# A change to a kernel

A Trainium2 kernel in raw Bass. Each change is traced through the code before it is run; then its result is given, and at the end why.

## The inputs

From the reference program:

~~~python
kernel_name = 'mk_flamingo_gated_d4_seqx_r4_757df6'
~~~

The reference program's inputs, by name, type and shape:

~~~text
x: float32 [4, 512, 512]
itok_BxS_13_99985: int32 [4, 512]
ctx_2048: float32 [4, 512, 512]
mask_BxS2_ik0: int32 [4, 512]
g_xattn: float32 [4]
g_ffn: float32 [4]
L0_ffn_W_up: float32 [2048, 512]
L0_ffn_W_gate: float32 [2048, 512]
L0_ffn_W_down: float32 [512, 2048]
L1_xattn_Wq: float32 [512, 512]
L1_xattn_bq: float32 [512]
L1_xattn_Wkv: float32 [512, 1024]
L1_xattn_bkv: float32 [1024]
L1_xattn_Wp: float32 [512, 512]
L1_xattn_bp: float32 [512]
L1_ffn_w_gate: float32 [2048, 512]
L1_ffn_w_up: float32 [2048, 512]
L1_ffn_w_down: float32 [512, 2048]
L1_ffn_ln_weight: float32 [2048]
L2_xattn_Wq: float32 [512, 512]
L2_xattn_bq: float32 [512]
L2_xattn_Wk: float32 [512, 512]
L2_xattn_bk: float32 [512]
L2_xattn_Wv: float32 [512, 512]
L2_xattn_bv: float32 [512]
L2_xattn_Wo: float32 [512, 512]
L2_xattn_bo: float32 [512]
L2_xattn_ln_gamma: float32 [512]
L2_xattn_ln_beta: float32 [512]
L2_xattn_residual_scale: float32 []
L2_ffn_w_fc: float32 [2048, 512]
L2_ffn_w_proj: float32 [512, 2048]
L3_ffn_weight: float32 [512, 512]
L3_ffn_bias: float32 [512]
~~~

## The kernel

This version passes the check below. Parts that the changes do not touch are left out, as marked.

~~~python
from collections import namedtuple
from contextlib import ExitStack, contextmanager
import concourse.bass as bass
from concourse import mybir
ALU = mybir.AluOpType
ACT = mybir.ActivationFunctionType
F32 = mybir.dt.float32
F16 = mybir.dt.float16
I32 = mybir.dt.int32
I16 = mybir.dt.int16
AX = mybir.AxisListType
RADD = bass.bass_isa.ReduceOp.add
RMAX = bass.bass_isa.ReduceOp.max
P = 128
D = 512
DC = D // P
N = 2048
T = N // P
B = 4
GT = 512
G = N // GT
TG = GT // P
F = 2048
FC = F // P
H = 16
HD = D // H
# ... lines 27 to 29 left out
ROUND = 12582912.0
# ... lines 31 to 35 left out
class Steps:
    def __init__(self, engine, sem):
        self.engine, self.sem, self.base, self.n = engine, sem, 0, 0
    def done(self, instruction):
        self.n += 1
        instruction.then_inc(self.sem, 1)
        self.engine.wait_ge(self.sem, self.base + self.n)
    def later(self, instruction):
        self.n += 1
        instruction.then_inc(self.sem, 1)
    def catch_up(self):
        self.engine.wait_ge(self.sem, self.base + self.n)
    @contextmanager
    def loop(self, count, per):
        base, n = self.base, self.n
        with self.engine.Fori(0, count) as i:
            self.base, self.n = base + n + i * per, 0
            yield i
            assert self.n == per, self.n
        self.base, self.n = base, n + count * per
@contextmanager
def stage(k, *names):
    k.blocks += 1
    sems = [k.nc.alloc_semaphore(f"{n}_{k.blocks}") for n in names]
    with ExitStack() as ctx:
        k.stages += 1
        class Stage(namedtuple("Semaphores", names)):
            pass
        s = Stage(*sems)
        s.sb = lambda name, shape, dt: ctx.enter_context(k.nc.sbuf_tensor(f"s{k.stages}_{name}", shape, dt))
        s.block = ctx.enter_context(k.nc.Block())
        yield s
    k.nc.clear_and_free_semaphores(sems)
    k.nc.all_engine_barrier()
@contextmanager
def memory(k):
    with ExitStack() as ctx:
        k.stages += 1
        yield lambda name, shape, dt: ctx.enter_context(k.nc.sbuf_tensor(f"m{k.stages}_{name}", shape, dt))
def cols(i, n):
    return slice(i * n, (i + 1) * n)
# ... lines 77 to 115 left out
    R = 4
# ... lines 117 to 273 left out
def ternary_weights(k, w, out, scale, floor, add):
    rows, width = w.shape
    R, C = rows // P, width // P
    count = float(rows * width)
    SLAB = 2048
    S = R * width // SLAB
    with stage(k, *(f"slab{j}_loaded" for j in range(S)), "vsteps", "sum_ready", "total_ready", "slab_ready", "turned", "copied") as s:
        loaded = s[:S]
# ... lines 282 to 288 left out
        sums = s.sb("sums", [P, 1], F32)
        half = s.sb("half", [P, 2], F32)
        blocks = [(r, c) for r in range(R) for c in range(C)]
        BANK = 8
# ... lines 293 to 417 left out
        rows, width = w.shape
# ... lines 419 to 438 left out
def quantised_heads(k, src, w, bias, scale, sq=None, ints=None, parts=None):
# ... lines 440 to 448 left out
        inv = s.sb("inv", [P, H], F32)
# ... lines 450 to 526 left out
def quantised_values(k, cT, w, bias, values, sv):
    with stage(k, "bias_loaded", "vsteps", "projected", "biased", "numbers_ready", "turned", "copied") as s:
# ... lines 529 to 531 left out
        inv = s.sb("inv", [P, DC], F32)
# ... lines 533 to 558 left out
        def _(act):
            act.wait_ge(s.bias_loaded, 16)
            for n in range(DC * G):
                o, g = n // G, n % G
                act.wait_ge(s.projected, n + 1)
                act.activation(vT[:, o, cols(g, GT)], k.ps[:, n % 4, :], ACT.Identity,
                               bias=bias_c[:, o:o + 1]).then_inc(s.biased, 1)
# ... lines 566 to 583 left out
def attention_quantised(k, qT, sq, kT, values, o):
    LN255 = 5.541263545158426
    HALF = N // 2
    R = 3
    NT = H * T
    HEADS = H // R * R
    assert T % R == H % R == 1 and (NT - 4) % (2 * R) == 0
    with stage(k, "loaded0", "loaded1", "loaded2", "padded", "scored", "shift_ready", "exp_ready", "vsteps", "psteps",
               "values_ready", "turned", "half0_copied", "half1_copied", "mixed", "evacuated") as s:
        loaded = (s.loaded0, s.loaded1, s.loaded2)
        qs = s.sb("qs", [P, R, N], F16)
        ks = s.sb("ks", [P, R, N], F16)
        prob = s.sb("prob", [P, R, N], I16)
        probT = s.sb("probT", [P, R, T, P], F16)
        hv = s.sb("hv", [P, R, T, HD], F16)
        top2 = s.sb("top2", [P, 2], F32)
        ntop = s.sb("ntop", [P, 1], F32)
        shift = s.sb("shift", [P, R], F32)
        z = s.sb("z", [P, 2, NT], F32)
        sums = s.sb("sums", [P, NT], F32)
# ... lines 604 to 620 left out
        def _(pool):
# ... lines 622 to 626 left out
            def head_values(head):
                if head >= R:
                    pool.wait_ge(s.mixed, T * (head - R + 1))
                pool.tensor_copy(hv[:, head % R, :, :], values[:, :, cols(head, HD)]).then_inc(s.values_ready, 1)
# ... lines 631 to 641 left out
        def _(pe):
            def score(u, half, hb, t):
                for m in range(2):
                    j = pe.matmul(pair(u, half)[:, m, :], qs[:, hb, bass.ds(t * P, P)],
                                  ks[:, hb, cols(2 * half + m, 512)], start=True, stop=True)
                j.then_inc(s.scored, 1)
# ... lines 648 to 652 left out
            def mix(n, u, hb):
                pe.wait_ge(s.half0_copied, n + 2)
                pe.wait_ge(s.half1_copied, n + 1)
                for m in range(T):
                    j = pe.matmul(output, probT[:, u, m, :], hv[:, hb, m, :],
                                  start=(m == 0), stop=(m == T - 1))
                j.then_inc(s.mixed, 1)
# ... lines 660 to 701 left out
        def _(act):
            act.preload_act_table(ACT.Exp)
            def exp(n, u, half):
                act.activation(prob[:, u, cols(half, HALF)], pair(u, half).rearrange("p m n -> p (m n)"), ACT.Exp,
                               bias=shift[:, u:u + 1], scale=sq[:, bass.ds(n, 1)],
                               accum_out=z[:, half, bass.ds(n, 1)]).then_inc(s.exp_ready, 1)
            def copy(n, u):
                act.wait_ge(s.turned, 2 * n + 2)
                act.activation(probT[:, u, 8:16, :].rearrange("p m n -> p (m n)"), turned(1, I16),
                               ACT.Copy).then_inc(s.half1_copied, 1)
# ... lines 712 to 725 left out
        def _(dve):
# ... lines 727 to 739 left out
            def copy(n, u):
                dve.wait_ge(s.turned, 2 * n + 1)
                dve.tensor_copy(probT[:, u, 0:8, :].rearrange("p m n -> p (m n)"), turned(0, I16)
                                ).then_inc(s.half0_copied, 1)
# ... lines 744 to 802 left out
def quantised_rows(k, out, step, floor):
    R = 4
    with stage(k, "vsteps", "stats_ready", "var_ready", "rstd_ready", "numbers_ready", "turned", "copied") as s:
# ... lines 806 to 810 left out
        inv = s.sb("inv", [P, R], F32)
# ... lines 812 to 851 left out
def bit_ffn(k, xT, step, w, scale, gate):
    FW = 512
    NF = F // FW
    with stage(k, "lnw_loaded", "power_ready", "vsteps", "scales_ready", "ug_ready", "silu_ready", "hid_ready", "square_ready",
# ... lines 856 to 861 left out
        shifted = s.sb("shifted", [P, F], F32)
# ... lines 863 to 874 left out
        inv = s.sb("inv", [P, 1], F32)
# ... lines 876 to 958 left out
        def _(dve):
# ... lines 960 to 968 left out
            def step_of(t, u, more):
# ... lines 970 to 974 left out
                for f in range(NF):
# ... lines 976 to 989 left out
                    if f >= 2:
# ... lines 991 to 993 left out
                        last = dve.tensor_scalar(numbers[:, u, half], shifted[:, half], ROUND, None, ALU.subtract)
# ... lines 995 to 1007 left out
def transposed_projection(k, src, wT, bias, parts):
    with stage(k, "bias_loaded", "projected", "biased", "hi_ready", "lo_ready") as s:
# ... lines 1010 to 1027 left out
        def _(act):
            act.wait_ge(s.bias_loaded, 16)
            with act.Fori(0, G) as g:
                for o in range(DC):
                    act.wait_ge(s.lo_ready, DC * g)
                    act.wait_ge(s.projected, DC * g + o + 1)
                    act.activation(rows[:, o, :], k.ps[:, o, :], ACT.Identity,
                                   bias=bias_c[:, o:o + 1]).then_inc(s.biased, 1)
# ... lines 1036 to 1075 left out
    for r, (lq, lk) in enumerate(STACK):
        sp.dma_start(qs[cols(r, HD), b, :], qT[cols(a, HD), lq, c, :]).then_inc(loaded[b], 16)
        sp.dma_start(ks[cols(r, HD), b, :], kT[cols(a, HD), lk, c, :]).then_inc(loaded[b], 16)
def load_stacks(sp, s, loaded, qs, ks, qT, kT, per_head):
    for head in range(H):
        load_stack(sp, s, loaded, qs, ks, qT, kT, per_head, head)
def attention_clipped(k, qT, kT, values):
    SCALE = float(HD) ** -0.5
    S = D
    KT = S // P
    with stage(k, "even_loaded", "odd_loaded", "mask_loaded", "mask_ready", "scored", "clipped", "exp_ready", "mixed", "vsteps",
               "values_ready", "ones_ready",
               "sums_ready", "num_ready", "inverted", "divided", "hi_ready", "lo_ready", "even_stored", "odd_stored") as s:
        loaded = (s.even_loaded, s.odd_loaded)
        stored = (s.even_stored, s.odd_stored)
        qs = s.sb("qs", [P, 2, N], F16)
        ks = s.sb("ks", [P, 2, N], F16)
        hv = s.sb("hv", [P, 2, T, 2 * HD], F32)
# ... lines 1094 to 1097 left out
        prob = s.sb("prob", [P, 2, KT, S], F32)
        num = s.sb("num", [P, 2, S], F32)
        sums = s.sb("sums", [P, 2, S], F32)
        inv = s.sb("inv", [P, 2, S], F32)
# ... lines 1102 to 1121 left out
        def _(pe):
            pe.nop().then_inc(s.mixed, 2)
            def item(head, a, b, following):
                n = B * head + b
                for t in range(KT):
                    pe.wait_ge(s.clipped, KT * n + t + 1)
                    if following is not None:
                        score(*following, t)
                    if t == 0:
                        pe.wait_ge(s.num_ready, n + 1)
                    pe.wait_ge(s.exp_ready, KT * n + t + 1)
                    j = pe.matmul(k.ps[0:2 * HD, 4 + b % 2, :], hv[:, a, b * KT + t, :], prob[:, b % 2, t, :],
                                  start=(t == 0), stop=(t == KT - 1))
                j.then_inc(s.mixed, 1)
            def score(a, b, t):
                pe.matmul(k.ps[:, t, :], ks[:, a, b * S + t * P:b * S + (t + 1) * P],
                          qs[:, a, b * S:(b + 1) * S], start=True, stop=True).then_inc(s.scored, 1)
# ... lines 1139 to 1153 left out
        def _(act):
# ... lines 1155 to 1157 left out
            def exps(n, b):
                for t in range(KT):
                    act.wait_ge(s.clipped, KT * n + t + 1)
                    act.activation(prob[:, b % 2, t, :], prob[:, b % 2, t, :], ACT.Exp,
                                   bias=mbias[:, b * KT + t:b * KT + t + 1],
                                   scale=mscale[:, b * KT + t:b * KT + t + 1]).then_inc(s.exp_ready, 1)
            def numerator(head, parity, b):
                if b == 0:
                    act.wait_ge(s.divided, head + 1)
                act.wait_ge(s.sums_ready, B * head + b + 1)
                act.activation(num[cols(b, HD), parity, :], k.ps[0:HD, 4 + b % 2, :], ACT.Copy
                               ).then_inc(s.num_ready, 1)
# ... lines 1170 to 1173 left out
            def one_head(head, parity, parts_free=None, last=False):
                for b in range(B):
                    numerator(head, parity, b)
                    if not last or b < 2:
                        exps(B * head + b + 2, (b + 2) % B)
                    if b == 1 and parts_free is not None:
                        hi(head - 2, parity, parts_free)
# ... lines 1181 to 1194 left out
        def _(pool):
# ... lines 1196 to 1198 left out
            def head_values(head):
                if head >= 2:
                    pool.wait_ge(s.mixed, B * (head - 1) + 2)
                pool.tensor_copy(hv[:, head % 2, :, 0:HD], values[:, :, head, :]).then_inc(s.values_ready, 1)
            def divide(head):
                pool.wait_ge(s.num_ready, B * (head + 1) + 2)
                pool.wait_ge(s.inverted, B * (head + 1))
                if head:
                    pool.wait_ge(s.lo_ready, head)
                pool.tensor_tensor(out[:], num[:, head % 2, :], inv[:, head % 2, :], ALU.mult).then_inc(s.divided, 1)
# ... lines 1209 to 1223 left out
        def _(dve):
# ... lines 1225 to 1233 left out
            def gather(n, b, parity):
                v.catch_up()
                dve.wait_ge(s.mixed, n + 3)
                dve.tensor_copy(sums[cols(b, HD), parity, :], k.ps[HD:2 * HD, 4 + b % 2, :]).then_inc(s.sums_ready, 1)
            def invert(quarter, parity):
                v.later(dve.reciprocal(inv[:, parity, cols(quarter, P)], sums[:, parity, cols(quarter, P)]))
# ... lines 1240 to 1271 left out
def project_normalise_add(k, src, wT, gate):
    R = 4
    with stage(k, "loaded", "scaled", "beta_added", "projected", "biased", "vsteps", "var_ready", "rstd_ready",
# ... lines 1275 to 1288 left out
        def _(sp):
            sp.dma_start(rs[:], k.i.L2_xattn_residual_scale.partition_broadcast(P)).then_inc(s.loaded, 16)
            sp.dma_start(bo[:], k.i.L2_xattn_bo.partition_broadcast(P)).then_inc(s.loaded, 16)
            sp.dma_start(gamma[:], k.i.L2_xattn_ln_gamma.partition_broadcast(P)).then_inc(s.loaded, 16)
            sp.dma_start(beta[:], k.i.L2_xattn_ln_beta.partition_broadcast(P)).then_inc(s.loaded, 16)
# ... lines 1294 to 1304 left out
        def _(act):
            act.wait_ge(s.loaded, 64)
            act.activation(gamma[:], gamma[:], ACT.Copy, scale=k.gate[:, gate:gate + 1]).then_inc(s.scaled, 1)
            act.activation(beta[:], beta[:], ACT.Copy, scale=k.gate[:, gate:gate + 1]).then_inc(s.scaled, 1)
        @s.block.gpsimd
        def _(pool):
            pool.memset(power[:], -0.5).then_inc(s.scaled, 1)
            pool.wait_ge(s.scaled, 3)
            for t in range(T):
                pool.tensor_tensor(k.x[:, t, :], k.x[:, t, :], beta[:], ALU.add).then_inc(s.beta_added, 1)
# ... lines 1315 to 1321 left out
        def _(dve):
            v = Steps(dve, s.vsteps)
            dve.wait_ge(s.loaded, 64)
            v.done(dve.tensor_scalar(rs[:], rs[:], 0.0, 0.3, ALU.max, ALU.min))
            v.done(dve.tensor_tensor(rs2[:], rs[:], rs[:], ALU.mult))
            for i in range(T // R):
                for u in range(R):
                    dve.wait_ge(s.projected, R * i + u + 1)
                    dve.tensor_tensor(delta[:, u, :], k.ps[:, u, :], bo[:], ALU.add).then_inc(s.biased, 1)
# ... lines 1331 to 1335 left out
                dve.tensor_scalar(var[:], mv[:, :, 1], rs2[:, 0:1], LN_EPS, ALU.mult, ALU.add).then_inc(s.var_ready, 1)
# ... lines 1337 to 1355 left out
def quantised_weights(k, w, out, scale, kind):
    rows, width = w.shape
    R, C = rows // P, width // P
    SLAB = 2048
    S = R * width // SLAB
    BANK = 8
    with stage(k, *(f"slab{j}_loaded" for j in range(S)), "vsteps", "max_ready", "total_ready", "slab_ready", "turned", "copied") as s:
        loaded = s[:S]
# ... lines 1364 to 1369 left out
        inv = s.sb("inv", [P, R], F32)
        blocks = [(r, c) for r in range(R) for c in range(C)]
        @s.block.sync
        def _(sp):
            for j in range(S):
                per = SLAB // width if width < SLAB else 1
                sp.dma_start(nat[:, cols(j, SLAB)].rearrange("p (r c) -> p r c", r=per),
                             w.rearrange("(r p) c -> p r c", p=P)[:, cols(j, per), :]).then_inc(loaded[j], 16)
# ... lines 1378 to 1383 left out
        def _(dve):
            v = Steps(dve, s.vsteps)
            if kind == "fp8":
                for j in range(S):
                    dve.wait_ge(loaded[j], 16)
                    v.done(dve.tensor_reduce(part[:, j:j + 1], nat[:, cols(j, SLAB)], AX.X, ALU.max,
                                             apply_absolute_value=True))
                dve.tensor_reduce(top[:], part[:], AX.X, ALU.max).then_inc(s.max_ready, 1)
                tensor_scale(k, v, dve, s, top, total[:], scale, inv[:, 0:1])
            else:
                for j in range(S):
                    dve.wait_ge(loaded[j], 16)
# ... lines 1396 to 1399 left out
            for j in range(S):
                y = nat[:, cols(j, SLAB)]
                if kind == "fp8":
                    v.done(dve.tensor_scalar(y, y, inv[:, 0:1], None, ALU.mult))
                    fp8_round(v, dve, y, bits[:])
                    dve.tensor_tensor(numbers[:, cols(j, SLAB)], y, bits[:], ALU.subtract).then_inc(s.slab_ready, 1)
                    v.catch_up()
                    dve.wait_ge(s.slab_ready, j + 1)
                else:
# ... lines 1409 to 1411 left out
                    dve.tensor_scalar(numbers[:], nat[:], ROUND, None, ALU.subtract).then_inc(s.slab_ready, 1)
        @s.block.tensor
        def _(pe):
            for b in range(0, len(blocks), BANK):
                pe.wait_ge(s.slab_ready, -(-(b + BANK) * P // SLAB))
                if b >= 4 * BANK:
                    pe.wait_ge(s.copied, b // BANK - 3)
# ... lines 1419 to 1422 left out
        def _(act):
            for b in range(0, len(blocks), BANK):
                act.wait_ge(s.turned, b // BANK + 1)
                r, c = blocks[b]
                bank = k.ps16[:, b // BANK % 4, :]
                if C >= BANK:
                    act.activation(out[:, c:c + BANK, cols(r, P)], bank.rearrange("p (c n) -> p c n", n=P),
                                   ACT.Copy).then_inc(s.copied, 1)
                else:
                    act.activation(out[:, :, r * P:(r + BANK // C) * P].rearrange("p c (r n) -> p r c n", n=P),
                                   bank.rearrange("p (r c n) -> p r c n", c=C, n=P),
                                   ACT.Copy).then_inc(s.copied, 1)
def fp8_rows(k, out, scale):
    R = 4
    with stage(k, "vsteps", "stats_ready", "var_ready", "rstd_ready", "max_ready", "total_ready", "numbers_ready",
# ... lines 1438 to 1445 left out
        inv = s.sb("inv", [P, 1], F32)
# ... lines 1447 to 1453 left out
        def _(dve):
# ... lines 1455 to 1461 left out
            dve.tensor_reduce(top[:], amax[:], AX.X, ALU.max).then_inc(s.max_ready, 1)
# ... lines 1463 to 1475 left out
        def _(pe):
            with pe.Fori(0, T // R) as i:
                for u in range(R):
                    pe.wait_ge(s.numbers_ready, R * i + u + 1)
                    pe.wait_ge(s.copied, R * i)
                    for c in range(DC):
                        j = pe.transpose(k.ps16[:, u, cols(c, P)], numbers[:, u, cols(c, P)], k.ident[:])
                    j.then_inc(s.turned, 1)
        @s.block.scalar
        def _(act):
            with act.Fori(0, T // R) as i:
                for u in range(R):
                    act.wait_ge(s.turned, R * i + u + 1)
                    act.activation(out[:, :, bass.ds((R * i + u) * P, P)],
                                   k.ps16[:, u, 0:D].rearrange("p (c n) -> p c n", c=DC),
                                   ACT.Copy).then_inc(s.copied, 1)
def fp8_ffn(k, xT, wfc, wproj, sx, sfc, sproj, gate):
    with stage(k, "vsteps", "first_ready", "first_used", "max_ready", "total_ready", "scale_ready", "root_ready",
# ... lines 1494 to 1496 left out
        tops = s.sb("tops", [P, G * FC], F32)
# ... lines 1498 to 1510 left out
        def _(pe):
            def up(g, n, bank):
                for c in range(DC):
                    i = pe.matmul(k.ps[:, bank, :], wfc[:, c, cols(n, P)], xT[:, c, bass.ds(g * GT, GT)],
# ... lines 1515 to 1550 left out
        def _(pool):
# ... lines 1552 to 1559 left out
            with pool.Fori(0, G) as g:
                for n in range(FC):
                    pool.wait_ge(s.hid_ready, FC * g + max(n - A + 1, 0))
                    pool.wait_ge(s.magic_ready, FC * g + n + 1)
                    pool.tensor_tensor(summed[:, n % A, :], y[:, n % A, :], bits[:, n % A, :],
                                       ALU.add).then_inc(s.sum_ready, 1)
        @s.block.vector
        def _(dve):
            v = Steps(dve, s.vsteps)
            with dve.Fori(0, G) as g:
                for n in range(FC):
                    dve.wait_ge(s.first_ready, FC * g + n + 1)
                    dve.tensor_reduce(tops[:, bass.ds(g * FC + n, 1)], k.ps[:, n % 8, :], AX.X,
                                      ALU.max).then_inc(s.first_used, 1)
            dve.wait_ge(s.first_used, G * FC)
            v.done(dve.tensor_reduce(top[:], tops[:], AX.X, ALU.max))
            dve.tensor_scalar(top[:], top[:], 0.0, None, ALU.max).then_inc(s.max_ready, 1)
            v.done(dve.tensor_tensor(sxw[:], sx, sfc, ALU.mult))
            v.done(dve.tensor_tensor(factor[:], sproj, k.gate[:, gate:gate + 1], ALU.mult))
            dve.wait_ge(s.total_ready, 1)
            v.done(dve.tensor_tensor(total[:], total[:], sxw[:], ALU.mult))
            v.done(dve.tensor_tensor(total[:], total[:], total[:], ALU.mult))
            dve.tensor_scalar(sh[:], total[:], 1.0 / 448.0, 1e-6, ALU.mult, ALU.max).then_inc(s.scale_ready, 1)
            dve.wait_ge(s.scale_ready, 1)
            v.done(dve.tensor_tensor(factor[:], factor[:], sh[:], ALU.mult))
            with v.loop(G, FC) as g:
                def magic(n):
                    dve.wait_ge(s.square_ready, FC * g + n + 1)
                    v.done(dve.tensor_scalar(bits[:, n % A, :].bitcast(I32), y[:, n % A, :].bitcast(I32), 0x7F800000,
                                             None, ALU.bitwise_and))
                    dve.tensor_scalar(bits[:, n % A, :], bits[:, n % A, :], 2.0 ** -6, 1.5 * 2.0 ** 20, ALU.max,
                                      ALU.mult).then_inc(s.magic_ready, 1)
                def finish(n):
                    dve.wait_ge(s.hid_used, FC * g + max(n - Q + 1, 0))
                    dve.wait_ge(s.sum_ready, FC * g + n + 1)
                    dve.tensor_tensor(hid[:, n % Q, :], summed[:, n % A, :], bits[:, n % A, :],
                                      ALU.subtract).then_inc(s.hid_ready, 1)
                for n in range(FC):
                    magic(n)
                    if n:
                        finish(n - 1)
                finish(FC - 1)
                dve.wait_ge(s.hid_used, FC * (g + 1))
                for t in range(TG):
                    x = k.x[:, TG * g + t, :]
                    dve.scalar_tensor_tensor(x, k.ps[:, YB + t, :], factor[:, 0:1], x, ALU.mult,
                                             ALU.add).then_inc(s.y_used, 1)
# ... lines 1607 to 1734 stand in the diff
        bias_bc = s.sb("bias_bc", [P, D], F32)
        ws_col = s.sb("ws_col", [P, DC, P], F32)
        ws_bc = s.sb("ws_bc", [P, D], F32)
        y = s.sb("y", [P, 4, D], F32)
        @s.block.sync
        def _(sp):
            sp.dma_start(bias_bc[:], bias.partition_broadcast(P)).then_inc(s.bias_loaded, 16)
            out = k.x_out.rearrange("(t p) d -> p t d", p=P)
            for t in range(0, T, 4):
                sp.wait_ge(s.x_ready, t + 4)
                sp.dma_start(out[:, t:t + 4, :], k.x[:, t:t + 4, :]).then_inc(s.stored, 16)
            sp.wait_ge(s.stored, 16 * T // 4)
        @s.block.tensor
        def _(pe):
            pe.wait_ge(s.spread, DC)
            for c in range(DC):
                j = pe.matmul(k.ps[:, 7, cols(c, P)], ws_col[:, c, :], k.ident32[:], start=True, stop=True)
            j.then_inc(s.scale_ready, 1)
            with pe.Fori(0, T // 4) as i:
                for u in range(4):
                    pe.wait_ge(s.scaled, 4 * i)
                    for c in range(DC):
                        j = pe.matmul(k.ps[:, u, :], xT[:, c, bass.ds((4 * i + u) * P, P)], w[:, c, :],
                                      start=(c == 0), stop=(c == DC - 1))
                    j.then_inc(s.projected, 1)
        @s.block.scalar
        def _(act):
            act.wait_ge(s.bias_loaded, 16)
            act.activation(bias_bc[:], bias_bc[:], ACT.Copy, scale=k.gate[:, gate:gate + 1]).then_inc(s.bias_scaled, 1)
        @s.block.gpsimd
        def _(pool):
            pool.wait_ge(s.bias_scaled, 1)
            for t in range(T):
                pool.tensor_tensor(k.x[:, t, :], k.x[:, t, :], bias_bc[:], ALU.add).then_inc(s.bias_added, 1)
        @s.block.vector
        def _(dve):
            for c in range(DC):
                dve.tensor_copy(ws_col[:, c, :], wscale[:, c:c + 1].broadcast_to([P, P])).then_inc(s.spread, 1)
            dve.wait_ge(s.scale_ready, 1)
            dve.tensor_scalar(ws_bc[:], k.ps[:, 7, :], k.gate[:, gate:gate + 1], None, ALU.mult).then_inc(s.spread, 1)
            dve.wait_ge(s.spread, DC + 1)
            with dve.Fori(0, T // 4) as i:
                for u in range(4):
# ... lines 1778 to 1780 left out
                    dve.scalar_tensor_tensor(y[:, u, :], k.ps[:, u, :], step[:, bass.ds(t, 1)], ws_bc[:], ALU.mult,
                                             ALU.mult).then_inc(s.scaled, 1)
                for u in range(4):
# ... lines 1784 to 1787 left out
                    dve.tensor_tensor(x, x, y[:, u, :], ALU.add).then_inc(s.x_ready, 1)
def store(k):
    with stage(k, "stored") as s:
# ... lines 1791 to 1794 left out
def scaled_gate(k, out, gate, scale):
    with stage(k, "unused") as s:
        @s.block.vector
        def _(dve):
            dve.tensor_tensor(out, k.gate[:, gate:gate + 1], scale, ALU.mult)
def gated_layers(nc, inputs, out, stages=8):
# ... lines 1801 to 1804 left out
    with ExitStack() as ctx:
        def sb(name, shape, dt):
            return ctx.enter_context(nc.sbuf_tensor(name, shape, dt))
# ... lines 1808 to 1810 left out
        k.gate = sb("gate", [P, 8], F32)
        k.ident32 = sb("ident32", [P, P], F32)
        k.ident = sb("ident", [P, P], F16)
        k.scale = sb("scale", [P, 8], F32)
        k.ps = ctx.enter_context(nc.psum_tensor("ps", [P, 8, 512], F32))
# ... lines 1816 to 1821 left out
def layer0_xattn(k):
    with memory(k) as sb:
        cT = sb("cT", [P, 2, DC, N], F16)
        hT = sb("hT", [P, 2, DC, N], F16)
# ... lines 1826 to 1828 left out
def layer0_ffn(k):
    with memory(k) as sb:
        w = Weights(up=sb("w_up", [P, DC, F], F16), gate=sb("w_gate", [P, DC, F], F16),
# ... lines 1832 to 1834 left out
        ternary_weights(k, k.i.L0_ffn_W_gate, w.gate, k.scale[:, 1:2], 0.0, 1e-8)
        ternary_weights(k, k.i.L0_ffn_W_down, w.down, k.scale[:, 2:3], 0.0, 1e-8)
        scaled_gate(k, factor[:], 4, k.scale[:, 2:3])
        hT = sb("hT", [P, 2, DC, N], F16)
        transposed_parts(k, hT)
        ternary_ffn(k, hT, w, k.scale, factor[:])
def layer1_xattn(k):
    with memory(k) as sb:
        qT = sb("qT", [P, DC, N], F16)
        kT = sb("kT", [P, 2, DC, N], F16)
# ... lines 1845 to 1847 left out
        scale = float(HD) ** -0.5
        with memory(k) as sb2:
            wkv = sb2("wkv", [P, 2, DC, 2 * D], F16)
            cT = sb2("cT", [P, 2, DC, N], F16)
            transposed_parts(k, cT, k.ctx_in)
            split_weights(k, k.i.L1_xattn_Wkv, wkv)
            quantised_heads(k, cT, wkv[:, :, :, 0:D], k.i.L1_xattn_bkv[0:D], 1.0, parts=kT)
            quantised_values(k, cT, wkv, k.i.L1_xattn_bkv[D:2 * D], values, sv)
        with memory(k) as sb2:
            wq = sb2("wq", [P, 2, DC, D], F16)
            hT = sb2("hT", [P, 2, DC, N], F16)
            split_weights(k, k.i.L1_xattn_Wq, wq)
            transposed_parts(k, hT)
            quantised_heads(k, hT, wq, k.i.L1_xattn_bq, scale, sq=sq[:].rearrange("p (h t) -> p t h", t=T), ints=qT)
        o = sb("o", [P, H, T, HD], F32)
        attention_quantised(k, qT, sq, kT, values, o)
        with memory(k) as sb2:
            wp = sb2("wp", [P, 2, DC, D], F16)
            oT = sb2("oT", [P, 2, DC, N], F16)
# ... lines 1867 to 1880 left out
def layer2_xattn(k):
    with memory(k) as sb:
        qT = sb("qT", [P, 2, DC, N], F16)
        kT = sb("kT", [P, 2, DC, N], F16)
# ... lines 1885 to 1898 left out
        transposed_parts(k, wT, k.i.L2_xattn_Wo, T=D // P)
# ... lines 1900 to 1909 left out
def layer3_xattn(k):
    with memory(k) as sb:
        qT = sb("qT", [P, 2, DC, N], F16)
        kT = sb("kT", [P, 2, DC, N], F16)
        ctx = sb("ctx", [P, T, D], F32)
# ... lines 1915 to 1947 left out
~~~

## The check

Each version is built for the chip and then run in the instruction-level simulator with its race detector on. The run must end, and the outputs must be finite and agree with the reference within bounds. A version can fail by a data race, a semaphore race, a deadlock, NaN or inf, wrong values, a read of memory that it has not written, or a refusal by the build. The simulator fills memory that was never written with NaN and refuses most reads of bytes that still belong to an earlier tile. The race detector takes semaphore waits and drains, with what follows from them, as order. Queue order serves between TensorE's matmuls and transposes, except in the row-tile case below; on another engine it does not order a compute instruction's write after an earlier compute instruction's read, whatever the distance. It also counts as data races, when nothing orders them, two engines on one PSUM bank and 32-partition quadrant, reads included; two matmuls from different row tiles of one tiling mode into one bank and quadrant; and two Pool instructions in which different Q7 cores both read or both write the same 16 partitions, the cores being counted from each operand's start partition. A wait on an engine's compute instruction covers its earlier compute instructions. Most reads of SBUF or PSUM bytes last written under another tensor's name are refused, padding included.

## Change 1, to the kernel above

~~~diff
--- before.py
+++ after.py
@@ -1607,128 +1607,282 @@
 def attention_causal(k, qT, kT, ctx, gate):
     SCALE = float(HD) ** -0.5
     MASKED = -10000.0 / SCALE
+    ONE = 1024.0
     S = D
     KT = S // P
-    with stage(k, "even_loaded", "odd_loaded", "ctx_loaded", "mask_steps", "scored", "shift_ready", "exp_ready",
-               "turned", "copied", "mixed", "vsteps", "added") as s:
-        loaded = (s.even_loaded, s.odd_loaded)
-        qs = s.sb("qs", [P, 2, N], F16)
-        ks = s.sb("ks", [P, 2, N], F16)
-        above = s.sb("above", [P, P], F16)
-        prob = s.sb("prob", [P, KT, S], F32)
-        probT = s.sb("probT", [P, 2, KT, P], F32)
-        ntop = s.sb("ntop", [P, KT], F32)
-        shift = s.sb("shift", [P, KT], F32)
-        z = s.sb("z", [P, 2, KT], F32)
-        rz = s.sb("rz", [P, KT], F32)
-        out = s.sb("out", [P, KT, HD], F32)
+    R = 4
+    ROWS = 3 * HD
+    START = (0, 512, 896, 1152)
+    with stage(k, "loaded0", "loaded1", "loaded2", "loaded3", "shifted0", "shifted1", "shifted2", "shifted3",
+               "ctx_loaded", "consts_ready", "top_scored", "top_read", "hi_ready", "shift_ready", "shift_turned",
+               "shift_copied", "scored", "exp_ready", "mixed", "values_ready", "sums_ready", "num_ready", "inverted",
+               "divided", "out_turned", "added") as s:
+        loaded = s[0:4]
+        shifted = s[4:8]
+        qs = s.sb("qs", [P, R, N], F16)
+        ks = s.sb("ks", [P, R, N], F16)
+        hv = s.sb("hv", [P, 2, T, 2 * HD], F32)
+        later = s.sb("later", [P, P], F16)
+        laterT = s.sb("laterT", [P, P], F16)
+        prob = s.sb("prob", [P, 2, 1280], F32)
+        ntop = s.sb("ntop", [P, 2, KT], F32)
+        shift = s.sb("shift", [P, 2, 2, KT], F16)
+        shiftT = s.sb("shiftT", [2 * KT, B, P], F16)
+        num = s.sb("num", [P, 2, S], F32)
+        sums = s.sb("sums", [P, 2, S], F32)
+        inv = s.sb("inv", [P, 2, S], F32)
+        out = s.sb("out", [P, S], F32)
+        top_at = [k.ps[:, 0, 0:P], k.ps[:, 0, P:3 * P], k.ps[:, 1, 0:3 * P], k.ps[:, 2, 0:4 * P]]
+        at = [k.ps[:, 3, 0:4 * P], k.ps[:, 4, 0:3 * P], k.ps[:, 5, 0:2 * P], k.ps[:, 5, 2 * P:3 * P]]
+        mixed_at, turned_at = k.ps[:, 6, :], k.ps[:, 7, :]
         @s.block.sync
         def _(sp):
+            def load(head):
+                c, a, r = head // 4, head % 4, head % R
+                if head >= R:
+                    sp.wait_ge(s.scored, 3 * B * (head - R + 1))
+                for m, (lq, lk) in enumerate(((0, 0), (1, 0), (0, 1))):
+                    sp.dma_start(qs[cols(m, HD), r, :], qT[cols(a, HD), lq, c, :]).then_inc(loaded[r], 16)
+                    sp.dma_start(ks[cols(m, HD), r, :], kT[cols(a, HD), lk, c, :]).then_inc(loaded[r], 16)
+            load(0)
             sp.dma_start(ctx[:], k.ctx_in.rearrange("(t p) d -> p t d", p=P)).then_inc(s.ctx_loaded, 16)
-            load_stacks(sp, s, loaded, qs, ks, qT, kT, B * KT)
+            load(1)
+            load(2)
+            sp.wait_ge(s.consts_ready, 6)
+            for head in range(H):
+                for b in range(B):
+                    sp.wait_ge(s.shift_copied, B * head + b + 1)
+                    for l in range(2):
+                        sp.dma_start(qs[ROWS + l:ROWS + l + 1, head % R, b * S:(b + 1) * S],
+                                     shiftT[cols(l, KT), b, :]).then_inc(shifted[b], 16)
+                if head + 3 < H:
+                    load(head + 3)
         @s.block.gpsimd
         def _(pool):
-            pool.memset(above[:], 0.0).then_inc(s.mask_steps, 1)
-            pool.wait_ge(s.mask_steps, 1)
-            pool.affine_select(out=above[:], in_=above[:], compare_op=ALU.is_ge, fill=MASKED, base=0,
-                               pattern=[[-1, P]], channel_multiplier=1).then_inc(s.mask_steps, 1)
+            pool.memset(later[:], 0.0).then_inc(s.consts_ready, 1)
+            pool.memset(laterT[:], 0.0).then_inc(s.consts_ready, 1)
+            pool.memset(qs[ROWS:P, :, :], 0.0).then_inc(s.consts_ready, 1)
+            pool.memset(ks[ROWS:P, :, :], 0.0).then_inc(s.consts_ready, 1)
+            pool.memset(hv[:, :, :, HD:2 * HD], 1.0).then_inc(s.consts_ready, 1)
+            pool.wait_ge(s.consts_ready, 5)
+            pool.memset(ks[ROWS:ROWS + 2, :, :], ONE).then_inc(s.consts_ready, 1)
+            pool.affine_select(out=later[:], in_=later[:], compare_op=ALU.is_ge, fill=MASKED, base=0,
+                               pattern=[[-1, P]], channel_multiplier=1).then_inc(s.consts_ready, 1)
+            pool.affine_select(out=laterT[:], in_=laterT[:], compare_op=ALU.is_ge, fill=MASKED, base=0,
+                               pattern=[[1, P]], channel_multiplier=-1).then_inc(s.consts_ready, 1)
+            pool.nop().then_inc(s.divided, 2)
+            def head_values(head):
+                if head >= 2:
+                    pool.wait_ge(s.mixed, B * (head - 1) + 2)
+                pool.tensor_copy(hv[:, head % 2, :, 0:HD], ctx[:, :, cols(head, HD)]).then_inc(s.values_ready, 1)
+            def divide(head):
+                pool.wait_ge(s.num_ready, B * (head + 1) + 1)
+                pool.wait_ge(s.inverted, B * (head + 1))
+                if head:
+                    pool.wait_ge(s.out_turned, head)
+                pool.tensor_tensor(out[:], num[:, head % 2, :], inv[:, head % 2, :], ALU.mult).then_inc(s.divided, 1)
+            pool.wait_ge(s.ctx_loaded, 16)
+            head_values(0)
+            head_values(1)
+            for head in range(1, H):
+                if head < H - 1:
+                    head_values(head + 1)
+                divide(head - 1)
+            divide(H - 1)
         @s.block.tensor
         def _(pe):
-            pe.nop().then_inc(s.turned, KT)
-            def score(a, b, q):
-                W = (q + 1) * P
-                pe.matmul(k.ps[:, q, 0:W], qs[:, a, b * S + q * P:b * S + (q + 1) * P], ks[:, a, b * S:b * S + W],
-                          start=True, stop=False)
-                pe.matmul(k.ps[:, q, q * P:W], k.ident[:], above[:], start=False, stop=True).then_inc(s.scored, 1)
-            def item(h, b, nxt, bank):
-                n = B * h + b
+            pe.nop().then_inc(s.mixed, 2)
+            def score_for_top(n, r, b):
                 for q in range(KT):
-                    pe.wait_ge(s.exp_ready, KT * n + q + 1)
-                    if nxt is not None:
-                        score(*nxt, q)
-                    pe.wait_ge(s.copied, KT * n + (1 if q == 3 else 0))
-                    for t in range(q + 1):
-                        j = pe.transpose(k.ps[:, 4 + q % 3, cols(t, P)], prob[:, q, cols(t, P)], k.ident32[:])
-                    j.then_inc(s.turned, 1)
+                    if q != 1:
+                        pe.wait_ge(s.top_read, 3 * n + max(q - 1, 0) + 1)
+                    W = (q + 1) * P
+                    pe.matmul(top_at[q], qs[0:ROWS, r, b * S + q * P:b * S + W], ks[0:ROWS, r, b * S:b * S + W],
+                              start=True, stop=False)
+                    j = pe.matmul(top_at[q][:, q * P:W], k.ident[:], later[:], start=False, stop=True)
                     if q:
-                        mix(h, b, q - 1, n)
-                mix(h, b, KT - 1, n)
-            def mix(h, b, q, n):
-                if q == 0:
-                    pe.wait_ge(s.added, n - 1 if b > 1 else B * h)
-                pe.wait_ge(s.copied, KT * n + q + 1)
-                for t in range(q + 1):
-                    j = pe.matmul(k.ps[:, 7, (b % 2 * KT + q) * HD:(b % 2 * KT + q + 1) * HD], probT[:, q % 2, t, :],
-                                  ctx[:, b * KT + t, bass.ds(h * HD, HD)], start=(t == 0), stop=(t == q))
+                        j.then_inc(s.top_scored, 1)
+            def turn_shift(n, b, bank_free):
+                pe.wait_ge(s.shift_ready, n + 1)
+                pe.wait_ge(s.added, bank_free)
+                pe.transpose(turned_at.bitcast(F16)[0:2 * KT, 0:P], shift[:, b % 2, :, :].rearrange("p l q -> p (l q)"),
+                             k.ident[:]).then_inc(s.shift_turned, 1)
+            def score(n, r, b, head):
+                pe.wait_ge(shifted[b], 32 * (head + 2))
+                for t in range(KT):
+                    if t != 3:
+                        pe.wait_ge(s.exp_ready, 3 * n + t + 1)
+                    keys = slice(b * S + t * P, b * S + (t + 1) * P)
+                    pe.matmul(at[t], ks[:, r, keys], qs[:, r, b * S + t * P:(b + 1) * S], start=True, stop=False)
+                    j = pe.matmul(at[t][:, 0:P], k.ident[:], laterT[:], start=False, stop=True)
+                    if t != 2:
+                        j.then_inc(s.scored, 1)
+            def mix(n, a, b):
+                pe.wait_ge(s.num_ready, n + 1)
+                for t in range(KT):
+                    if t != 3:
+                        pe.wait_ge(s.exp_ready, 3 * n + t + 4)
+                    j = pe.matmul(mixed_at[0:2 * HD, t * P:S], hv[:, a, b * KT + t, :],
+                                  prob[:, b % 2, START[t]:START[t] + S - t * P], start=(t == 0), stop=(t == KT - 1))
                 j.then_inc(s.mixed, 1)
-            def heads(hp, last):
-                for a in range(2):
-                    for b in range(B):
-                        if b < B - 1:
-                            nxt = (a, b + 1)
-                        elif last and a == 1:
-                            nxt = None
-                        else:
-                            pe.wait_ge(loaded[1 - a], 128 * (hp + a) + 128)
-                            nxt = (1 - a, 0)
-                        item(2 * hp + a, b, nxt, 0)
-            pe.wait_ge(s.mask_steps, 2)
-            pe.wait_ge(s.ctx_loaded, 16)
-            pe.wait_ge(s.even_loaded, 128)
-            for q in range(KT):
-                score(0, 0, q)
-            with pe.Fori(0, H // 2 - 1) as hp:
-                heads(hp, False)
-            heads(H // 2 - 1, True)
+            def turn_output(head):
+                pe.wait_ge(s.divided, head + 3)
+                for q in range(KT):
+                    j = pe.transpose(turned_at[:, cols(q, P)], out[:, cols(q, P)], k.ident32[:])
+                j.then_inc(s.out_turned, 1)
+            def one_head(head, r, loads, finish, last=False):
+                pe.wait_ge(s.values_ready, head + 1)
+                for b in range(B):
+                    n = B * head + b
+                    if finish and b == 2:
+                        pe.wait_ge(s.shift_copied, n + 4 if not last else B * H)
+                        turn_output(head - 2)
+                    if not last:
+                        if b == 0:
+                            pe.wait_ge(loaded[(r + 1) % R], loads)
+                        score_for_top(n + B, (r + 1) % R, b)
+                    if b < B - 1:
+                        score(n + 1, r, b + 1, head)
+                    elif not last:
+                        score(n + 1, (r + 1) % R, 0, head + 1)
+                    mix(n, r % 2, b)
+                    if not last:
+                        turn_shift(n + B, b, (head - 1 + (b >= 2) if finish else 1))
+            pe.wait_ge(s.consts_ready, 8)
+            pe.wait_ge(loaded[0], 96)
+            for b in range(B):
+                score_for_top(b, 0, b)
+                turn_shift(b, b, 1)
+            score(0, 0, 0, 0)
+            one_head(0, 0, 96, False)
+            one_head(1, 1, 96, False)
+            with pe.Fori(0, H // R - 1) as c:
+                for a in range(R):
+                    one_head(R * c + 2 + a, (2 + a) % R, 96 * (c + 1 + (a + 3) // R), True)
+            one_head(H - 2, 2, 96 * (H // R), True)
+            one_head(H - 1, 3, None, True, last=True)
+            pe.wait_ge(s.added, H - 1)
+            turn_output(H - 2)
+            pe.wait_ge(s.added, H)
+            turn_output(H - 1)
         @s.block.scalar
         def _(act):
             act.preload_act_table(ACT.Exp)
-            with act.Fori(0, H) as h:
+            for b in range(B):
+                act.nop().then_inc(shifted[b], 32)
+            act.nop().then_inc(s.num_ready, 1)
+            act.nop().then_inc(s.exp_ready, 3)
+            def copy_shift(n, b, head):
+                act.wait_ge(shifted[b], 32 * (head + 1))
+                act.wait_ge(s.shift_turned, n + 1)
+                act.activation(shiftT[:, b, :], turned_at.bitcast(F16)[0:2 * KT, 0:P], ACT.Copy
+                               ).then_inc(s.shift_copied, 1)
+            def exps(n, b):
+                act.wait_ge(s.mixed, n + 1)
+                for j in range(3):
+                    width = (4 - j) * P if j < 2 else 3 * P
+                    act.wait_ge(s.scored, 3 * n + j + 1)
+                    act.activation(prob[:, b % 2, START[j]:START[j] + width], k.ps[:, 3 + j, 0:width], ACT.Exp,
+                                   scale=SCALE).then_inc(s.exp_ready, 1)
+            def numerator(n, b, parity, head):
+                if b == 0:
+                    act.wait_ge(s.divided, head + 1)
+                act.wait_ge(s.sums_ready, n + 1)
+                act.activation(num[cols(b, HD), parity, :], mixed_at[0:HD, :], ACT.Copy).then_inc(s.num_ready, 1)
+            def one_head(head, parity, first=False, last=False):
                 for b in range(B):
-                    for q in range(KT):
-                        n = KT * (B * h + b) + q
-                        W = (q + 1) * P
-                        act.wait_ge(s.turned, n + 1)
-                        act.wait_ge(s.shift_ready, n + 1)
-                        act.activation(prob[:, q, 0:W], k.ps[:, q, 0:W], ACT.Exp, bias=shift[:, q:q + 1], scale=SCALE,
-                                       accum_out=z[:, b % 2, q:q + 1]).then_inc(s.exp_ready, 1)
+                    n = B * head + b
+                    if b:
+                        numerator(n - 1, b - 1, parity, head)
+                    elif not first:
+                        numerator(n - 1, B - 1, 1 - parity, head - 1)
+                    if not last or b < B - 1:
+                        exps(n + 1, (b + 1) % B)
+                    if not last:
+                        copy_shift(n + B, b, head + 1)
+            for b in range(B):
+                copy_shift(b, b, 0)
+            exps(0, 0)
+            one_head(0, 0, first=True)
+            one_head(1, 1)
+            with act.Fori(0, H // 2 - 2) as i:
+                for a in range(2):
+                    one_head(2 * i + 2 + a, a)
+            one_head(H - 2, 0)
+            one_head(H - 1, 1, last=True)
+            numerator(B * H - 1, B - 1, 1, H - 1)
         @s.block.vector
         def _(dve):
-            v = Steps(dve, s.vsteps)
-            def maximum(n, q):
-                dve.wait_ge(s.scored, KT * n + q + 1)
-                v.done(dve.tensor_reduce(ntop[:, q:q + 1], k.ps[:, q, 0:(q + 1) * P], AX.X, ALU.max, negate=True))
-                dve.tensor_scalar(shift[:, q:q + 1], ntop[:, q:q + 1], SCALE, None, ALU.mult).then_inc(s.shift_ready, 1)
-            def copy(n, q):
-                dve.wait_ge(s.turned, KT * n + q + 1 + KT)
-                dve.wait_ge(s.mixed, KT * n + max(q - 1, 0))
-                dve.tensor_copy(probT[:, q % 2, 0:q + 1, :],
-                                k.ps[:, 4 + q % 3, 0:(q + 1) * P].rearrange("p (t n) -> p t n", n=P)
-                                ).then_inc(s.copied, 1)
-            def finish(h, b, n):
+            v = Steps(dve, s.inverted)
+            def tops(n, b):
+                u = b % 2
+                for q in range(KT):
+                    if q != 0:
+                        dve.wait_ge(s.top_scored, 3 * n + q)
+                    else:
+                        dve.wait_ge(s.top_scored, 3 * n + 1)
+                    j = dve.tensor_reduce(ntop[:, u, q:q + 1], top_at[q], AX.X, ALU.max, negate=True)
+                    if q:
+                        j.then_inc(s.top_read, 1)
+                dve.wait_ge(s.top_read, 3 * n + 6)
+                dve.tensor_scalar(shift[:, u, 0, :], ntop[:, u, :], 1.0 / ONE, None, ALU.mult).then_inc(s.hi_ready, 1)
+                dve.wait_ge(s.hi_ready, n + 1)
+                dve.scalar_tensor_tensor(shift[:, u, 1, :], ntop[:, u, :], 1.0 / ONE, shift[:, u, 0, :], ALU.mult,
+                                         ALU.subtract).then_inc(s.shift_ready, 1)
+            def gather(n, b, parity):
+                dve.wait_ge(s.mixed, n + 3)
+                dve.tensor_copy(sums[cols(b, HD), parity, :], mixed_at[HD:2 * HD, :]).then_inc(s.sums_ready, 1)
+            def invert(quarter, parity):
+                v.later(dve.reciprocal(inv[:, parity, cols(quarter, P)], sums[:, parity, cols(quarter, P)]))
+            def gather_and_invert(n, b, parity, head):
                 v.catch_up()
-                dve.wait_ge(s.exp_ready, KT * n + KT)
-                v.done(dve.reciprocal(rz[:], z[:, b % 2, :]))
-                v.done(dve.tensor_scalar(rz[:], rz[:], k.gate[:, gate:gate + 1], None, ALU.mult))
-                dve.wait_ge(s.mixed, KT * n + KT)
-                v.done(dve.tensor_tensor(out[:], k.ps[:, 7, b % 2 * KT * HD:(b % 2 + 1) * KT * HD].rearrange(
-                    "p (q d) -> p q d", d=HD), rz[:].unsqueeze(2).broadcast_to([P, KT, HD]), ALU.mult))
-                x = k.x[:, b * KT:(b + 1) * KT, bass.ds(h * HD, HD)]
-                dve.tensor_tensor(x, x, out[:], ALU.add).then_inc(s.added, 1)
-                dve.wait_ge(s.added, n + 1)
-            def head(h, last):
+                gather(n, b, parity)
+                dve.wait_ge(s.sums_ready, n + 1)
+                dve.wait_ge(s.divided, head)
+                invert(b, 1 - parity)
+            def add(head):
+                dve.wait_ge(s.out_turned, head + 1)
+                x = k.x[:, :, bass.ds(head * HD, HD)].rearrange("p (b q) d -> p q b d", q=KT)
+                dve.scalar_tensor_tensor(x, turned_at.rearrange("p (q b d) -> p q b d", q=KT, b=B),
+                                         k.gate[:, gate:gate + 1], x, ALU.mult, ALU.add).then_inc(s.added, 1)
+            def one_head(head, parity, last=False):
                 for b in range(B):
-                    n = B * h + b
-                    for q in range(KT):
-                        if not (last and b == B - 1):
-                            maximum(n + 1, q)
-                        copy(n, q)
-                    finish(h, b, n)
-            for q in range(KT):
-                maximum(0, q)
-            with v.loop(H - 1, B * (KT + 3)) as h:
-                head(h, False)
-            head(H - 1, True)
+                    n = B * head + b
+                    if b:
+                        gather_and_invert(n - 1, b - 1, parity, head)
+                    else:
+                        gather_and_invert(n - 1, B - 1, 1 - parity, head - 1)
+                    if b == 2:
+                        add(head - 2)
+                    if not last:
+                        tops(n + B, b)
+            dve.nop().then_inc(s.top_read, 3)
+            dve.nop().then_inc(s.added, 1)
+            for b in range(B):
+                tops(b, b)
+            for b in range(B):
+                if b:
+                    gather(b - 1, b - 1, 0)
+                tops(B + b, b)
+            for b in range(B):
+                n = B + b
+                if b:
+                    gather_and_invert(n - 1, b - 1, 1, 1)
+                else:
+                    gather(n - 1, B - 1, 0)
+                tops(n + B, b)
+            with v.loop(H // 2 - 2, 2 * B) as i:
+                for a in range(2):
+                    one_head(2 * i + 2 + a, a)
+            one_head(H - 2, 0)
+            one_head(H - 1, 1, last=True)
+            gather_and_invert(B * H - 1, B - 1, 1, H - 1)
+            add(H - 2)
+            dve.wait_ge(s.sums_ready, B * H)
+            dve.wait_ge(s.divided, H)
+            for b in range(B):
+                invert(b, 1)
+            add(H - 1)
 def int8_linear(k, xT, step, w, wscale, bias, gate):
     with stage(k, "bias_loaded", "bias_scaled", "bias_added", "spread", "scale_ready", "projected", "scaled",
                "x_ready", "stored") as s:
~~~

### Trace

1. Hunks, in order.
- Constants: ONE = 1024, R = 4, ROWS = 96, START.
- Semaphores: all renamed, with per-batch `shifted` and per-slot `loaded`.
- Tiles: four-slot `qs`/`ks`, `hv` with ones, `later`, `laterT`, `prob` 1280 wide, `ntop`, `shift`, `shiftT`, `num`, `sums`, `inv`, `out`.
- PSUM: banks 0-2 hold the top scores, 3-5 the scores, 6 the mix, and 7 both `turned_at` uses.
- sync: `load(head)` and shift-row DMAs into partitions 96-97.
- gpsimd: memsets, two masks, head values, divide.
- tensor: `score_for_top`, `turn_shift`, `score`, `mix`, `turn_output`.
- scalar: `copy_shift`, `exps`, `numerator`.
- vector: `tops`, `gather`, `invert`, `add`.

2. Loads. Each load gives 6 x 16 = 96, and PE waits for 96 per use of a slot. `load(head)` with head >= 4 waits for `scored` at 12 * (head - 3). PE posts three per item (t = 0, 1, 3), so head 4 waits for 12, the whole of head 0. A second load of a slot therefore cannot fill PE's earlier wait. This closes.

3. Stack rows. Pool zeroes partitions 96-127 of `qs` and `ks`, waits for 5, then writes ONE into `ks` rows 96-97. Sync waits for 6 before its row DMAs, and PE for 8. `score` multiplies rows 96-97 by hi and lo of ntop/1024, which subtracts the maximum. The rest is 0 x 0, and every byte is written. `later[p, j]` keeps p >= j (query on partitions). `laterT` keeps j >= p (key on partitions). MASKED is about -56569, within fp16.

4. Banks 0-2. `top_read` starts at 3 from the DVE nop. PE at item n, q = 0 waits for 3n+1, which is item n-1's q = 1 read and so covers bank 0. q = 2 and q = 3 wait for 3n+2 and 3n+3. q = 0 and q = 1 share bank 0, but the q = 0 group is complete before `start=True` for q = 1 clears the bits. By the Trainium skill's PSUM page that clears bits and keeps data.

5. `ntop` and `shift` reuse at n+2. DVE first waits for `top_scored` of n+2. PE issued that after `turn_shift(n)`, which waited for `shift_ready` n+1. Both earlier reads are covered.

6. Banks 3-5. `exp_ready` starts at 3. `score` waits for 3n+1..3n+3, the previous item's three exps. `mix` waits for 3n+4..3n+6. The widths are 512, 384 and 384, filling `prob` from 0, 512 and 896 to 1280. t = 3 starts at 1152 = 896 + 256, as START says.

7. Bank 6. `mix(n)` waits for `num_ready` n+1, so numerator n-1 is done. That numerator waited for `sums_ready` n, so DVE's gather is done too. The first matmul covers all 512 columns, and the later ones are subsets.

8. `shifted[b]`. The ACT nop gives 32 and each head adds 2 x 16. Score of head 0 waits for 64. `copy_shift` waits for 32 * (head + 1), so the previous row DMAs have read `shiftT`. New DMAs need `shift_copied`, so no foreign increment reaches those waits.

9. Bank 7 between items in the steady part. Question: does `turn_shift(n + B)` wait for ACT's read in `copy_shift(n + B - 1)`? ACT's order is `copy_shift(n - 1 + B)` and then `numerator(n - 1)`, which brings `num_ready` to n+1. PE's `mix(n)` waits for that just before `turn_shift(n + B)`. For n = 0, `mix(0)` waits for exp_ready 4, posted by `exps(0)` after all four prologue copies. Covered here.

10. Bank 7 in the prologue. PE runs `for b in range(B): score_for_top(b, 0, b); turn_shift(b, b, 1)`. Every transpose targets `turned_at.bitcast(F16)[0:2 * KT, 0:P]`, the same 8 partitions and 128 halfwords. ACT runs `copy_shift(b, b, 0)`: it waits for `shift_turned` b+1, then reads that same slice.
- Before `turn_shift(1)`, PE waits in `score_for_top(1)` for `top_read` at 4, 5 and 6, all posted by DVE.
- It then waits for `shift_ready` 2, posted by DVE, and `added` 1, posted by the DVE nop.
- DVE's `tops(0)` and `tops(1)` wait only for `top_scored` (PE), `top_read` and `hi_ready` (DVE). None of them depends on an ACT instruction.
- `shift_copied` is awaited by sync, and by PE only in `one_head` at b == 2.

Nothing orders ACT's read of item 0 before PE's write of item 1. The same gap stands for items 1/2 and 2/3. The Trainium skill says TensorE writing and ScalarE reading one bank and quadrant at once is a collision, so the bytes and the bank are both exposed. A slow ACT, for example behind its Exp table load, would even copy a later item's shift.

11. Bank 7 output. In head 2, b = 2 (n = 10), PE waits for `shift_copied` 14, item 13's copy, then for `divided` 3. The last turned shift is item 13, so it is covered. The next `turn_shift` waits for `added` head - 1 = 1 for b < 2 and head = 2 for b >= 2, with the nop counted. At b = 2 it needs add(0). Fine.

12. Progress. divide(0) needs `num_ready` 5 (nop plus four numerators) and `inverted` 4. DVE posts three inverts in its third prologue loop and the fourth at b = 0 of head 2, before PE's `turn_output(0)` at b = 2. `v.loop` counts 2B = 8 inverts per trip, as run. No cycle appears.

13. Space and operands. `qT`, `kT`, `ctx` and `k.x` take 128 KiB. The new tiles take roughly 66 KiB, leaving about 14 KiB below 208 KiB before small tiles. `add` uses three free dimensions with one PSUM input. The Pool operands are all SBUF. No refusal stands out.

14. Weighing. The steady-state handoffs close by the counts. The prologue's reuse of bank 7 has no ACT-to-PE edge on any schedule, and it comes near the beginning of this stage. The forecast is a data race between `copy_shift(0)` on ACT and `turn_shift(1)` on PE, ahead of any value comparison.

Verdict before the run: it fails with a data race (chance of passing: 5 in 100).

### Result

The version was refused by the build.

~~~text
AssertionError: scalar_tensor_tensor: in1 lowers to [[8192, 128], [512, 4], [2048, 4], [1, 32]], which has 3 free dimensions of more than one element; the compiler back end takes at most two besides the partition dimension (contiguous dimensions merge: slice or rearrange the operand so that they do, or issue one scalar_tensor_tensor per outer index) (the compiler back end: "ScalarTensorTensor instruction requires 2D or 3D inputs")
  line 1814, in attention_causal: @s.block.vector
  line 1876, in _: one_head(2 * i + 2 + a, a)
  line 1856, in one_head: add(head - 2)
  line 1846, in add: dve.scalar_tensor_tensor(x, turned_at.rearrange("p (q b d) -> p q b d", q=KT, b=B),
~~~

## Trying a fix

The build refuses `add`'s `scalar_tensor_tensor`: its `in1`, the rearranged `x`, keeps steps 512 (q), 2048 (b) and 1 (d), counts 4, 4, 32. Those are three free dimensions that cannot merge; two are allowed. The change's `p q b d` view set this off. A repair must issue one instruction per batch and post `added` once, on the last, because bank 7's waits count heads.

Two further gaps need closing. As step 10 found, the prologue's `turn_shift` needs `shift_copied`. The Pool memsets starting at partition 96 put cores 0 and 1 on partitions 96-127, where cores 6 and 7 write for full-height memsets and `affine_select`; only `wait_ge(s.consts_ready, 5)` separates any of them. Waits at 2, 4 and 6 separate the rest.

~~~diff
--- before.py
+++ after.py
@@ -1662,9 +1662,12 @@
             pool.memset(later[:], 0.0).then_inc(s.consts_ready, 1)
             pool.memset(laterT[:], 0.0).then_inc(s.consts_ready, 1)
+            pool.wait_ge(s.consts_ready, 2)
             pool.memset(qs[ROWS:P, :, :], 0.0).then_inc(s.consts_ready, 1)
             pool.memset(ks[ROWS:P, :, :], 0.0).then_inc(s.consts_ready, 1)
+            pool.wait_ge(s.consts_ready, 4)
             pool.memset(hv[:, :, :, HD:2 * HD], 1.0).then_inc(s.consts_ready, 1)
             pool.wait_ge(s.consts_ready, 5)
             pool.memset(ks[ROWS:ROWS + 2, :, :], ONE).then_inc(s.consts_ready, 1)
+            pool.wait_ge(s.consts_ready, 6)
             pool.affine_select(out=later[:], in_=later[:], compare_op=ALU.is_ge, fill=MASKED, base=0,
                                pattern=[[-1, P]], channel_multiplier=1).then_inc(s.consts_ready, 1)
@@ -1753,4 +1756,6 @@
             for b in range(B):
                 score_for_top(b, 0, b)
+                if b:
+                    pe.wait_ge(s.shift_copied, b)
                 turn_shift(b, b, 1)
             score(0, 0, 0, 0)
@@ -1843,7 +1848,10 @@
             def add(head):
                 dve.wait_ge(s.out_turned, head + 1)
-                x = k.x[:, :, bass.ds(head * HD, HD)].rearrange("p (b q) d -> p q b d", q=KT)
-                dve.scalar_tensor_tensor(x, turned_at.rearrange("p (q b d) -> p q b d", q=KT, b=B),
-                                         k.gate[:, gate:gate + 1], x, ALU.mult, ALU.add).then_inc(s.added, 1)
+                turned = turned_at.rearrange("p (q b d) -> p q b d", q=KT, b=B)
+                for b in range(B):
+                    x = k.x[:, cols(b, KT), bass.ds(head * HD, HD)]
+                    j = dve.scalar_tensor_tensor(x, turned[:, :, b, :], k.gate[:, gate:gate + 1], x, ALU.mult,
+                                                 ALU.add)
+                j.then_inc(s.added, 1)
             def one_head(head, parity, last=False):
                 for b in range(B):
~~~

Each batch slice has free counts 4 and 32 on both sides, so the refusal goes. `added` still rises once per head, on the last add. The prologue wait needs only the previous `copy_shift`, which needs only its own transpose, so no cycle forms; the Pool waits count earlier Pool instructions alone. No tile is added. What remains open is a fault after the build, such as a handoff or value error the refusal hid; a pass is the likelier outcome. Chance of passing: 77 in 100.

The patched version passed the check.

The run confirms that one add per batch cures the refusal and that the patched version, not run on a chip, passes the check. No run tested the prologue and Pool waits alone. The sentence "A repair must issue one instruction per batch" is too strict: one instruction per `q` would also leave two free dimensions. The forecast's "needs only its own transpose" omits `act.wait_ge(shifted[b], 32 * (head + 1))`, which ACT's own nop meets.

## Why change 1 failed

Free dimensions of more than one element merge only when the outer step equals the inner step times the inner count, and the instruction's limit applies to what remains. The PSUM input was contiguous, so the residual decided the case. Before the change, `finish` took one batch, `k.x[:, b * KT:(b + 1) * KT, ...]`, so time tiles and columns were the two free dimensions of its add.

On a chip. The build refuses this version, so no program exists and nothing reaches a chip.

The trace in hindsight. Step 13 went wrong. It wrote that "`add` uses three free dimensions with one PSUM input" and then "No refusal stands out", without testing the count against this instruction's limit. A build refusal also comes before any race, so step 14's ranking could not stand.

The fault of step 10 holds in the printed code, but the refused version never ran, so no run shows it. The patched version orders that reuse with a `shift_copied` wait in the prologue.

Step 1 says the semaphores are all renamed, but `ctx_loaded`, `scored`, `shift_ready`, `exp_ready`, `mixed` and `added` keep their names; nothing later rests on this. Step 3 also passed over which Q7 cores the Pool memsets use. `laterT[:]` starts at partition 0, so core 6 writes 96-111, while `qs[ROWS:P, :, :]` starts at 96, so core 0 writes them, with no wait between. By the check's rule that is a race; the patched version puts waits there, and no run shows the race itself.

To carry over. When a change rearranges or slices an operand of `scalar_tensor_tensor`, write out each operand's [step, count] pairs, merge only where the outer step equals the inner step times the inner count, and compare the remaining free dimensions of more than one element with the two that the message allows, before ranking any race.
